# A change to a kernel

A Trainium2 kernel in raw Bass. Each change is traced through the code before it is run; then its result is given, and at the end why.

## The inputs

From the reference program:

~~~python
kernel_name = 'mk_adaln_ffn_d2_seqx_r4_bd91c2'
~~~

The reference program's inputs, by name, type and shape:

~~~text
x: float32 [128, 64, 1024]
cond_128: float32 [128, 128]
fside_S_0: float32 [64]
L0_cond_W0: float32 [128, 128]
L0_cond_b0: float32 [128]
L0_cond_W1: float32 [128, 128]
L0_cond_b1: float32 [128]
L0_cond_W2: float32 [128, 8]
L0_cond_b2: float32 [8]
L0_cond_weight: float32 [8, 64, 64, 1]
L0_cond_bias_k: float32 [8, 64]
L0_ffn_W_base: float32 [1024, 1024]
L0_ffn_b_base: float32 [1024]
L0_ffn_W_gate: float32 [8, 1024]
L0_ffn_W_thr: float32 [1, 1024]
L0_ffn_b_thr: float32 [1]
L0_ffn_A: float32 [8, 16, 1024]
L0_ffn_B: float32 [8, 1024, 16]
L1_cond_weight: float32 [64, 16, 9]
L1_cond_c_weight: float32 [64, 128]
L1_ffn_gate_w: float32 [8, 1024]
L1_ffn_base_w: float32 [1024, 1024]
L1_ffn_base_b: float32 [1024]
L1_ffn_lora_A: float32 [8, 16, 1024]
L1_ffn_lora_B: float32 [8, 1024, 16]
~~~

## The kernel

This version passes the check below. Parts that the changes do not touch are left out, as marked.

~~~python
import concourse.bass as bass
from concourse import mybir
from contextlib import ExitStack
F32 = mybir.dt.float32
F32R = mybir.dt.float32r
U32 = mybir.dt.uint32
ALU = mybir.AluOpType
ACT = mybir.ActivationFunctionType
AX = mybir.AxisListType
P = 128
C = 64
H = 1024
KT = H // P
HB = 512
E_, R_ = 8, 16
ER = E_ * R_
NAG = (ER + E_ + 2, ER + E_)
G, GC = 4, 16
TAPS, REACH = 9, 4
BR = 8
Q = H // BR
EIGHTHS = ((0, 3), (3, 6), (6, 8))
BANK0 = tuple(a * H // BR for a, _ in EIGHTHS)
UP_EIGHTHS = (0, 1, 2, 6, 3, 4, 5, 7)
BANKN = tuple((b - a) * H // BR for a, b in EIGHTHS)
NW = H + NAG[0]
BG = P // GC
SHIFT_ROWS = ((0, 112), (112, P - 1))
SHIFTS = 16 * len(SHIFT_ROWS)
STORE0 = 16 * (1 + BG)
# ... lines 31 to 39 stand in the diff
NC = 4
CH = H // NC
def bcast(ap, axis, n):
    v = ap.unsqueeze(axis)
    shape = list(v.shape)
    shape[axis] = n
    return v.broadcast_to(shape)
def build(nc, x, condw, condr, mixw, l0w, l0b, l0B, convw, l1w, l1b, l1B, out):
    NT = x.shape[0]
    STEPS = NT // P
    STORED0 = STORE0 * (STEPS // 2)
    x1 = nc.dram_tensor("x1_scratch", [NT, H], F32).ap()
    x1b = nc.dram_tensor("x1_block_scratch", [NT, H], F32).ap()
    rows = nc.dram_tensor("row_scratch", [2, STEPS, P], F32).ap()
    atts = nc.dram_tensor("att_scratch", [2, STEPS, MODES], F32).ap()
    with ExitStack() as ctx:
        def sb(name, shape, dt=F32):
            return ctx.enter_context(nc.sbuf_tensor(name, shape, dt))
        def sem(name):
            return ctx.enter_context(nc.semaphore(name))
        stage = sb("stage", [P, KT, NW])
        Whi, Wlo = sb("Whi", [P, KT, NW], F32R), sb("Wlo", [P, KT, NW], F32R)
        Bhi, Blo = sb("Bhi", [P, 2, H], F32R), sb("Blo", [P, 2, H], F32R)
        CT = sb("CT", [P, G, 2, 2, P], F32R)
        shifted = sb("shifted", [P, 2, HB])
        bias = sb("bias", [P, H])
        Xraw = sb("Xraw", [P, 2, H])
        Xhi, Xlo = sb("Xhi", [P, H], F32R), sb("Xlo", [P, H], F32R)
        Y = sb("Y", [P, H])
        Yhi, Ylo = sb("Yhi", [P, 2, H], F32R), sb("Ylo", [P, 2, H], F32R)
        res = sb("res", [P, 2, H])
        outb = sb("outb", [P, 2, H])
        row = sb("row", [P, 2, P])
        attb = sb("attb", [P, STEPS, MODES])
        mixbuf = sb("mixbuf", [P, 2, MODES * C])
        mixT, prod = (mixbuf[:, i, :].rearrange("p (k o) -> p k o", k=MODES) for i in range(2))
        side = mixbuf[:, :, :]
        agg = sb("agg", [P, C])
        M = sb("M", [P, 2, P], F32R)
# ... lines 79 to 90 left out
        diff, idxf, e2, s2, r2 = small[:, 1:2], small[:, 56:58], small[:, 58:59], small[:, 59:60], small[:, 60:61]
        hot2, hot12 = small[:, 24:32], small[:, 32:40]
        psB = ctx.enter_context(nc.psum_tensor("psB", [P, 6, HB], F32))
# ... lines 94 to 101 stand in the diff
        conds = outb[:, 1, 0:condw.shape[1]]
        w0s, emb, w1s = (conds[:, k * P:(k + 1) * P] for k in range(3))
        w2s, cws = conds[:, 3 * P:3 * P + MODES], conds[:, 3 * P + MODES:3 * P + MODES + C]
        b0s, b1s = conds[:, 456:457], conds[:, 457:458]
        condrs = Y[:, 2 * P:2 * P + condr.shape[0] - MODES * C]
# ... lines 107 to 113 left out
        arow, crow = outb[0:STEPS, 1, 768:896], outb[0:STEPS, 1, 896:1024]
        flat = stage[:, KT - 2:KT, :].rearrange("p k n -> p (k n)")
        b1raw = flat[:, 0:H]
        craw = flat[:, H:H + G * 2 * P].rearrange("p (g w n) -> p g w n", g=G, w=2)
        b0raw = outb[:, 0, :]
        cond_in, condr_in, mix_in = sem("cond_in"), sem("condr_in"), sem("mix_in")
        b0_in, bias_in = sem("b0_in"), sem("bias_in")
        w_in = [sem(f"w_in{k}") for k in range(KT)]
        l1s_in, conv_zero, conv_in = sem("l1s_in"), sem("conv_zero"), sem("conv_in")
        ident_zero, consts = sem("ident_zero"), sem("consts")
        mm_cond, act_cond, dve_cond = sem("mm_cond"), sem("act_cond"), sem("dve_cond")
        diag_zero, diag_in = sem("diag_zero"), sem("diag_in")
        row_copied, att_copied = sem("row_copied"), sem("att_copied")
        cond_out, att_in = sem("cond_out"), sem("att_in")
# ... lines 128 to 133 stand in the diff
        row_loaded = [sem(f"row_loaded{p}") for p in range(2)]
        stored = [sem(f"stored{p}") for p in range(2)]
        side_zero, side_out, side_in, y_sum = sem("side_zero"), sem("side_out"), [sem(f"side_in{h}") for h in range(2)], sem("y_sum")
        x_hi, x_lo = sem("x_hi"), sem("x_lo")
        prod_ready, agg_ready, m_hi, m_lo = sem("prod_ready"), sem("agg_ready"), sem("m_hi"), sem("m_lo")
        mixed, y_part, y_chunk, yhi_half, ylo_half = sem("mixed"), sem("y_part"), sem("y_chunk"), sem("yhi_half"), sem("ylo_half")
        base_done, ag_copied = sem("base_done"), sem("ag_copied")
        nmax_ready, exp_ready, gate0 = sem("nmax_ready"), sem("exp_ready"), sem("gate0")
        m8_ready, diff_ready, exp2_ready, gate1 = sem("m8_ready"), sem("diff_ready"), sem("exp2_ready"), sem("gate1")
        hw_ready, tr_done, ht_hi, ht_lo = sem("hw_ready"), sem("tr_done"), sem("ht_hi"), sem("ht_lo")
        wts_ready, up_done = sem("wts_ready"), sem("up_done")
        res_ready, rest_added, o_done = sem("res_ready"), sem("rest_added"), sem("o_done")
        def as_f32(ap):
            return ap.bitcast(F32)
        def run(eng, step):
# ... lines 149 to 152 left out
            for lay in range(2):
                first = lay * STEPS
                for n in range(PEELED[lay]):
                    peeled(first + n)
                with eng.Fori((first + PEELED[lay]) // 2, (first + STEPS) // 2 - 1) as j:
                    step(j, 0, lay, lay, lay, lay)
                    step(j, 1, lay, lay, lay, lay)
                peeled(first + STEPS - 2)
                peeled(first + STEPS - 1)
        def before(j, par):
            return (j, 0) if par else (j - 1, 1)
        def after(j, par):
            return (j + 1, 0) if par else (j, 1)
        block = ctx.enter_context(nc.Block())
        @block.sync
# ... lines 168 to 174 stand in the diff
                sp.dma_start(row[:, par, :], rows[layer, bass.ds(n - layer * STEPS, 1), :].rearrange("a t -> (a t)")
                             .partition_broadcast(P)).then_inc(row_loaded[par], 16)
            sp.dma_start(conds, condw).then_inc(cond_in, 16)
            sp.dma_start(Xraw[:, 0, 0:H], x[0:P, :]).then_inc(x_loaded[0], 16)
# ... lines 179 to 190 stand in the diff
            sp.dma_start(rows[0], arow).then_inc(cond_out, 16)
            sp.dma_start(rows[1], crow).then_inc(cond_out, 16)
            sp.wait_ge(cond_out, 48)
            for a in range(2):
                sp.dma_start(attb[a * C:(a + 1) * C, :, :].rearrange("p s k -> p (s k)"),
                             atts[a].rearrange("s k -> (s k)").partition_broadcast(C)).then_inc(att_in, 16)
            def conv_weights(rs):
                for r in rs:
                    to = craw[r * GC:(r + 1) * GC, :, :, :].rearrange("p g w (t o) -> p g w t o", o=GC)
                    t0, t1 = max(0, r - REACH), min(BR, r + REACH + 1)
                    u0 = t0 + REACH - r
                    sp.dma_start(to[:, :, 0, t0:t1, :], convw[:, :, u0:u0 + t1 - t0, :]).then_inc(conv_in, 16)
                    if r < REACH:
                        t0, t1, u0 = r + REACH, BR, 0
# ... lines 205 to 221 stand in the diff
                    for h in range(2):
# ... lines 223 to 244 stand in the diff
            def shift(j, par, h):
                m = 2 * j + par - STEPS
                sp.wait_ge(side_out, NC * m + NC)
                if isinstance(m, int) and m == 0:
                    sp.wait_ge(side_zero, 1)
                for p0, p1 in SHIFT_ROWS:
                    here, there = slice(p0, p1), slice(p0 + 1, p1 + 1)
                    src, dst = (there, here) if h else (here, there)
                    sp.dma_start(shifted[dst, h, :], side[src, h, :]).then_inc(side_in[h], 16)
            def store(j, par, layer):
                n = 2 * j + par
                sp.wait_ge(o_done, n + 1)
                to = x1 if layer == 0 else out
                sp.dma_start(to[bass.ds((n - layer * STEPS) * P, P), :], outb[:, par, :]).then_inc(stored[par], 16)
# ... lines 259 to 268 left out
        def _(pool):
# ... lines 270 to 272 left out
            pool.affine_select(out=ident[:, :], in_=ident[:, :], compare_op=ALU.not_equal, fill=1.0, base=0,
                               pattern=[[-1, P]], channel_multiplier=1).then_inc(consts, 1)
            for e in range(E_):
                last = pool.memset(iota[:, e:e + 1], float(e))
# ... lines 277 to 283 stand in the diff
                pieces = PIECES if layer == 0 else 1
                for i in range(pieces):
                    piece = slice(i * w // pieces, (i + 1) * w // pieces)
                    last = pool.tensor_tensor(Wlo[:, k, piece], stage[:, k, piece], as_f32(Whi[:, k, piece]),
                                              ALU.subtract)
                last.then_inc(w_loP, 1)
            def low_x(j, par, layer):
                n = 2 * j + par
                w = H // PIECES
# ... lines 293 to 314 stand in the diff
                    if isinstance(j, int) and n == STEPS:
                        pool.wait_ge(bias_in, 32)
                    pool.wait_ge(r_loaded[par], 16 * (j - STEPS // 2 + 1))
                    for i in range(PIECES):
                        piece = slice(i * H // PIECES, (i + 1) * H // PIECES)
                        last = pool.tensor_tensor(res[:, par, piece], res[:, par, piece], bias[:, piece], ALU.add)
                    last.then_inc(res_ready, 1)
            pool.wait_ge(bias_in, 16)
            residual(0, 0, 0)
            pool.wait_ge(mm_cond, 10)
            pool.wait_ge(cond_out, 48)
            residual(0, 1, 0)
            def step(j, par, lay0, lay, lay1, lay2):
                n = 2 * j + par
# ... lines 329 to 335 stand in the diff
                        split_lo(k, 1)
                if lay1 is not None and not (isinstance(j, int) and n == 0):
                    residual(*after(j, par), lay1)
                if isinstance(j, int) and n == 1:
                    pool.wait_ge(w_hi, KT)
                    pool.wait_ge(w_lo, len(LOW_W[0]))
# ... lines 342 to 347 stand in the diff
                    pool.tensor_tensor(CT[:, :, 1, :, :], craw, as_f32(CT[:, :, 0, :, :]), ALU.subtract)\
                        .then_inc(s_loP, 1)
# ... lines 350 to 371 stand in the diff
                nc.scalar.copy(M[C:P, 0, C:P], agg[C:P, :]).then_inc(m_hi, 1)
            def split_y(j, par, layer, halves):
                n = 2 * j + par
                if 0 in halves and not (isinstance(j, int) and j == 0):
                    act.wait_ge(base_done, n - 1)
                for h in halves:
                    if layer == 0:
                        act.wait_ge(y_chunk, NC * n + 2 * h + 2)
                    else:
                        act.wait_ge(y_sum, 2 * (n - STEPS) + h + 1)
                    nc.scalar.copy(Yhi[:, par, h * HB:(h + 1) * HB], Y[:, h * HB:(h + 1) * HB])\
                        .then_inc(yhi_half, 1)
            def copy_side(j, par, chunks):
                m = 2 * j + par - STEPS
                for c in chunks:
                    act.wait_ge(y_chunk, NC * (m + STEPS) + c + 1)
# ... lines 388 to 392 left out
                    bank = psT[:, c % 2, :].rearrange("p (b s t o) -> p b s t o", b=2, s=2, t=BR)
                    to = side.rearrange("p h (t b o) -> p b (h t) o", t=REACH, b=BG)
                    nc.scalar.copy(to[:, 2 * c:2 * c + 2], bank[:, :, 1]).then_inc(side_out, 1)
            def split_w(k, layer):
                act.wait_ge(w_in[k], 16 * (layer + 1))
                if layer:
                    if k < KT - 1:
                        act.wait_ge(base_tile, k + 1)
                    else:
                        act.wait_ge(base_done, STEPS)
                w = H + NAG[layer]
                nc.scalar.copy(Whi[:, k, 0:w], stage[:, k, 0:w]).then_inc(w_hi, 1)
            act.wait_ge(mm_cond, 1)
            nc.scalar.activation(h0, psG[:, 0:P], ACT.Gelu, bias=b0s).then_inc(act_cond, 1)
            act.wait_ge(mm_cond, 3)
            nc.scalar.activation(h1, psW[:, 0:P], ACT.Gelu, bias=b1s).then_inc(act_cond, 1)
            act.wait_ge(dve_cond, 2)
            for a in range(2):
                nc.scalar.activation(ex[:, a, :], lg[:, a, :], ACT.Exp, bias=nmx2[:, a:a + 1],
                                     accum_out=sum2[:, a:a + 1]).then_inc(act_cond, 1)
            high_x(0, 0, 0)
            act.wait_ge(consts, 3)
# ... lines 415 to 427 stand in the diff
            def step(j, par, lay0, lay, lay1, lay2):
                n = 2 * j + par
                last_of_0 = isinstance(j, int) and n == STEPS - 1
                if lay0 is not None:
                    weigh(*before(j, par), lay0)
                if lay1 == 0:
                    split_y(*after(j, par), 0, range(0, 1))
                    if lay2 is not None:
                        high_x(j + 1, par, lay2)
                    if lay0 is not None:
                        high_ht(*before(j, par))
                    split_y(*after(j, par), 0, range(1, 2))
# ... lines 440 to 488 left out
        def _(dve):
            def mixing_matrix(n):
                nc.vector.tensor_tensor(prod, mixT, bcast(attv(n), 2, C), ALU.mult)\
                    .then_inc(prod_ready, 1)
                dve.wait_ge(prod_ready, n + 1)
                if not (isinstance(n, int) and n == 0):
                    dve.wait_ge(m_hi, n)
                nc.vector.tensor_reduce(agg[:, :], prod.rearrange("p k o -> p o k"), AX.X, ALU.add)\
                    .then_inc(agg_ready, 1)
            def low_m(n):
                dve.wait_ge(agg_ready, n + 1)
                dve.wait_ge(m_hi, n + 1)
                nc.vector.tensor_tensor(M[0:C, 1, 0:C], agg[0:C, :], as_f32(M[0:C, 0, 0:C]), ALU.subtract)
                nc.vector.tensor_tensor(M[C:P, 1, C:P], agg[C:P, :], as_f32(M[C:P, 0, C:P]), ALU.subtract)\
                    .then_inc(m_lo, 1)
            def attv(n):
                if isinstance(n, int):
                    return att1 if n == 1 else attb[:, n, :]
                return attb[:, bass.ds(n, 1), :].rearrange("p a k -> p (a k)")
            def evacuate_y(j, par, layer, chunks):
                n = 2 * j + par
                if 0 in chunks and isinstance(n, int) and n < 2:
                    dve.wait_ge(row_copied, n + 1)
                elif 0 in chunks:
                    dve.wait_ge(row_loaded[par], 16 * j)
                for c in chunks:
                    h = c // 2
# ... lines 516 to 526 stand in the diff
                        y = Y[:, :].rearrange("p (t b o) -> p b t o", t=BR, b=BG)[:, 2 * c:2 * c + 2]
                        add = bcast(row[:, par, c * 2 * GC:(c + 1) * 2 * GC].rearrange("p (b o) -> p b o", b=2), 2, BR)
                        nc.vector.tensor_tensor(y, bank[:, :, 0], add, ALU.add).then_inc(y_chunk, 1)
            def add_shifted(j, par, h):
                m = 2 * j + par - STEPS
                dve.wait_ge(side_in[h], SHIFTS * (m + 1))
                dve.wait_ge(y_chunk, NC * (m + STEPS) + NC)
                y = Y[:, h * HB:(h + 1) * HB]
                nc.vector.tensor_tensor(y, shifted[:, h, :], y, ALU.add).then_inc(y_sum, 1)
            def split_y(j, par, layer, halves):
                n = 2 * j + par
                for h in halves:
                    dve.wait_ge(yhi_half, 2 * n + h + 1)
                    nc.vector.tensor_tensor(Ylo[:, par, h * HB:(h + 1) * HB], Y[:, h * HB:(h + 1) * HB],
                                            as_f32(Yhi[:, par, h * HB:(h + 1) * HB]), ALU.subtract)\
                        .then_inc(ylo_half, 1)
            def split_w(k, layer):
                dve.wait_ge(w_hi, KT * layer + k + 1)
                w = H + NAG[layer]
                nc.vector.tensor_tensor(Wlo[:, k, 0:w], stage[:, k, 0:w], as_f32(Whi[:, k, 0:w]), ALU.subtract)\
                    .then_inc(w_lo, 1)
# ... lines 548 to 553 left out
            def emit(j, par, layer):
# ... lines 555 to 560 left out
                to = outb[:, par, :].rearrange("p (r q) -> p r q" if layer == 0 else "p (q r) -> p r q", r=BR)
                for b, (r0, r1) in enumerate(EIGHTHS):
# ... lines 563 to 568 left out
                    last = nc.vector.tensor_tensor(
# ... lines 570 to 574 left out
            nc.vector.tensor_tensor(lg, psG[0:STEPS, 128:144].rearrange("p (a k) -> p a k", a=2),
                                    bcast(b2s[:, 0:E_], 1, 2), ALU.add).then_inc(dve_cond, 1)
            dve.wait_ge(dve_cond, 1)
            nc.vector.tensor_reduce(nmx2, lg, AX.X, ALU.max, negate=True).then_inc(dve_cond, 1)
            nc.vector.tensor_tensor(crow.rearrange("p (a o) -> p a o", a=2),
                                    psT[0:STEPS, 0, 0:P].rearrange("p (a o) -> p a o", a=2),
                                    bcast(cbs, 1, 2), ALU.add).then_inc(dve_cond, 1)
# ... lines 582 to 585 left out
            nc.vector.tensor_tensor(att, ex, bcast(rec2, 2, MODES), ALU.mult).then_inc(dve_cond, 1)
            dve.wait_ge(mix_in, 32)
            dve.wait_ge(mm_cond, 5)
            nc.vector.tensor_tensor(prod, mixT, bcast(att_banks[0], 2, C), ALU.mult).then_inc(prod_ready, 1)
            dve.wait_ge(mm_cond, 6)
            nc.vector.tensor_copy(att_turned, att_turned_bank).then_inc(dve_cond, 1)
            dve.wait_ge(prod_ready, 1)
            nc.vector.tensor_reduce(agg[:, :], prod.rearrange("p k o -> p o k"), AX.X, ALU.add).then_inc(agg_ready, 1)
            dve.wait_ge(mm_cond, 8)
# ... lines 595 to 613 stand in the diff
                nc.vector.tensor_reduce(nmax, logits, AX.X, ALU.max, negate=True).then_inc(nmax_ready, 1)
                dve.wait_ge(exp_ready, n + 1)
                nc.vector.tensor_scalar(den[:, 1:2], texp, 1.0, 8.0, ALU.add, ALU.mult).then_inc(gate0, 1)
                dve.wait_ge(gate0, g + 1)
                nc.vector.reciprocal(rec, den).then_inc(gate0, 1)
                dve.wait_ge(gate0, g + 2)
                nc.vector.tensor_scalar(adapted, eg, rec[:, 0:1], rec[:, 1:2], ALU.mult, ALU.subtract)\
                    .then_inc(gate0, 1)
                dve.wait_ge(gate0, g + 3)
                nc.vector.tensor_scalar(wrelu, adapted, 0.0, 0.0, ALU.max, ALU.add, accum_out=wsum).then_inc(gate0, 1)
                dve.wait_ge(gate0, g + 4)
                nc.vector.scalar_tensor_tensor(guard, wsum, 0.0, wsum, ALU.is_equal, ALU.add).then_inc(gate0, 1)
# ... lines 626 to 648 left out
            def weigh(j, par, layer):
                n = 2 * j + par
                w = NAG[layer]
                bank = psB[:, 3 * par + 2, BANKN[2]:BANKN[2] + w]
                dve.wait_ge(base_done, n + 1)
                nc.vector.tensor_copy(ag[:, 0:w], bank).then_inc(ag_copied, 1)
                (gates0 if layer == 0 else gates1)(j, par, bank[:, ER:ER + E_]).then_inc(wts_ready, 1)
# ... lines 656 to 659 left out
                nc.vector.tensor_tensor(hw[:, :].rearrange("p (e r) -> p e r", e=E_),
                                        ag[:, 0:ER].rearrange("p (e r) -> p e r", e=E_),
                                        bcast(wts, 2, R_), ALU.mult).then_inc(hw_ready, 1)
            def low_ht(j, par):
                n = 2 * j + par
                dve.wait_ge(ht_hi, n + 1)
                nc.vector.tensor_tensor(HTlo[:, :], turned(par), as_f32(HThi[:, :]), ALU.subtract).then_inc(ht_lo, 1)
            def step(j, par, lay0, lay, lay1, lay2):
                n = 2 * j + par
                last_of_0 = isinstance(j, int) and n == STEPS - 1
                if lay0 is not None:
                    weigh(*before(j, par), lay0)
# ... lines 672 to 686 stand in the diff
                    split_y(*after(j, par), 0, range(0, 1))
                    evacuate_y(*after(j, par), 0, range(3, NC))
                    if lay0 is not None:
                        low_ht(*before(j, par))
                        add_rest(*before(j, par))
                    split_y(*after(j, par), 0, range(1, 2))
                    if lay2 == 0:
                        low_m(n + 2)
                    if lay0 is not None:
                        emit(*before(j, par), lay0)
                elif last_of_0:
                    evacuate_y(*after(j, par), 1, range(NC))
# ... lines 699 to 731 left out
        def _(pe):
            mm = nc.tensor.matmul
            def mix(j, par, layer, c):
                n = 2 * j + par
                if c == 0:
                    pe.wait_ge(x_hi, n + 1)
                    pe.wait_ge(x_lo, n + 1)
                    if layer == 0:
                        pe.wait_ge(m_hi, n + 1)
                        pe.wait_ge(m_lo, n + 1)
                    elif isinstance(j, int) and n == STEPS:
                        pe.wait_ge(s_hi, 3)
                        pe.wait_ge(s_loP, 2)
                if layer == 1 and not (isinstance(j, int) and n == STEPS and c < 2):
                    pe.wait_ge(side_out, NC * (n - STEPS) + c - 1)
                elif not (isinstance(n, int) and n == 0 and c < 2):
                    pe.wait_ge(y_chunk, NC * n + c - 1)
                for t in range(2):
# ... lines 750 to 756 stand in the diff
                        hi, lo = (CT[:, k % G, s, :, :].rearrange("p w n -> p (w n)") for s in range(2))
                        mm(to, Xhi[:, xs], hi, start=True, stop=False)
                        mm(to, Xhi[:, xs], lo, start=False, stop=False)
                        last = mm(to, Xlo[:, xs], hi, start=False, stop=True)
                last.then_inc(mixed, 1)
            def base(j, par, layer, k, banks=range(3)):
                n = 2 * j + par
                if k % (KT // 2) == 0:
                    pe.wait_ge(yhi_half, 2 * n + 1 + 2 * k // KT)
# ... lines 766 to 772 stand in the diff
                yh, yl = Yhi[:, par, k * P:(k + 1) * P], Ylo[:, par, k * P:(k + 1) * P]
                for y, w in ((yh, Whi), (yh, Wlo), (yl, Whi)):
                    for b in banks:
                        cols = BANKN[b] + (NAG[layer] if b == 2 else 0)
                        last = mm(psB[:, 3 * par + b, 0:cols], y, w[:, k, BANK0[b]:BANK0[b] + cols],
                                  start=(k == 0 and y is yh and w is Whi), stop=(k == KT - 1 and y is yl))
                if isinstance(j, int) and n == STEPS - 1 and k < KT - 1:
                    last.then_inc(base_tile, 1)
                if k == KT - 1 and 2 in banks:
                    last.then_inc(base_done, 1)
            def turn(j, par):
# ... lines 784 to 787 left out
                mm(turned(par), hw[:, :], ident[:, :], start=True, stop=True, is_transpose=True).then_inc(tr_done, 1)
            def up(j, par, layer, banks=range(2)):
# ... lines 790 to 795 left out
                for y, w in ((HThi, Bhi), (HThi, Blo), (HTlo, Bhi)):
                    for b in banks:
                        last = mm(psB[:, 3 * par + b, :], y[:, :], w[:, layer, b * HB:(b + 1) * HB],
                                  start=False, stop=(y is HTlo), skip_group_check=True)
                last.then_inc(up_done, 1)
            pe.wait_ge(cond_in, 16)
            mm(psG[:, 0:P], w0s, emb, start=True, stop=True).then_inc(mm_cond, 1)
            for a in range(2):
                last = mm(psT[0:STEPS, 0, a * C:(a + 1) * C], emb[:, a * STEPS:(a + 1) * STEPS], cws,
                          start=True, stop=True)
            last.then_inc(mm_cond, 1)
            pe.wait_ge(act_cond, 1)
            mm(psW[:, 0:P], w1s, h0, start=True, stop=True).then_inc(mm_cond, 1)
            pe.wait_ge(act_cond, 2)
            for a in range(2):
                last = mm(psG[0:STEPS, 128 + a * E_:128 + (a + 1) * E_], h1[:, a * STEPS:(a + 1) * STEPS], w2s,
                          start=True, stop=True)
            last.then_inc(mm_cond, 1)
            pe.wait_ge(consts, 3)
# ... lines 815 to 821 stand in the diff
            def spread_att(n):
                for a in range(2):
                    last = mm(att_banks[n][a * C:(a + 1) * C, :], one_tile(n, C), att[:, a, :], start=True, stop=True)
                last.then_inc(mm_cond, 1)
            spread_att(0)
            mm(att_turned_bank, att_flat, ident[0:STEPS, 0:STEPS], start=True, stop=True).then_inc(mm_cond, 1)
            spread_att(1)
            pe.wait_ge(diag_in, 32)
# ... lines 830 to 845 stand in the diff
                    turn(*before(j, par))
                    for k in range(2):
                        base(j, par, lay, k, (0,))
                    up(*before(j, par), lay0)
                    for k in range(2, KT):
                        base(j, par, lay, k, (0,))
                    turn(j, par)
                    for k in range(2):
                        base(j, par, lay, k, (1,))
                    up(j, par, lay, (0,))
                    for k in range(2, KT):
# ... lines 857 to 863 stand in the diff
                        turn(*before(j, par))
                    for c in range(NC):
                        if k == mix_after[c] and lay1 is not None:
                            mix(*after(j, par), lay1, c)
                    if k == UP_AFTER[lay] and lay0 is not None:
# ... lines 869 to 907 left out
~~~

## The check

Each version is built for the chip and then run in the instruction-level simulator with its race detector on. The run must end, and the outputs must be finite and agree with the reference within bounds. A version can fail by a data race, a semaphore race, a deadlock, NaN or inf, wrong values, a read of memory that it has not written, or a refusal by the build. The simulator fills memory that was never written with NaN and refuses most reads of bytes that still belong to an earlier tile.

## Change 1, to the kernel above

~~~diff
--- before.py
+++ after.py
@@ -31,9 +31,11 @@
 MODES = 8
 MIX_AFTER = (0, 1, 2, 3)
 CONV_AFTER = (0, 1, 2, 2)
-MIX_AFTER_FIRST = (3, 4, 5, 6)
-LOW_W = ((3, 4, 5, 6, 7), (0, 2, 4, 6))
-LOW_W_POOL = ((0, 1, 2), (1, 3, 5, 7))
+MIX_AFTER_FIRST = (5, 6, 7, 8)
+MIX_AFTER_SECOND = (1, 2, 3, 4)
+LOW_W = ((2, 3, 4, 5, 6, 7), (0, 2, 4, 6))
+LOW_W_POOL = ((0, 1), (1, 3, 5, 7))
+SUMMED = 2
 PEELED = (4, 2)
 TURN_AFTER, UP_AFTER = (4, 2), (5, 3)
 PIECES = 4
@@ -94,8 +96,17 @@
         psT = ctx.enter_context(nc.psum_tensor("psT", [P, 2, HB], F32))
         psG, psW = psB[:, 0, :], psB[:, 1, :]
         att_banks, att_turned_bank = (psB[:, 3, 0:MODES], psB[:, 0, 256:256 + MODES]), psB[0:2 * MODES, 4, 0:STEPS]
-        arow_bank, row_banks = psB[0:STEPS, 5, 0:P], (psB[:, 2, 0:P], psB[:, 1, 256:256 + P])
+        arow_bank, row_banks = psB[0:STEPS, 5, 0:P], (psB[:, 2, 0:P], psB[:, 3, 256:256 + P])
         unread = psB[:, 5, 256:256 + P]
+        def x_tile(j, par):
+            return shifted[:, :, :].rearrange("p h n -> p (h n)") if isinstance(j, int) and 2 * j + par == 2 else Xraw[:, par, :]
+        def wait_for_x(eng, j, par):
+            if isinstance(j, int) and 2 * j + par == 2:
+                eng.wait_ge(x2_loaded, 16)
+            elif par or (isinstance(j, int) and j == 0):
+                eng.wait_ge(x_loaded[par], 16 * (j + 1))
+            else:
+                eng.wait_ge(x_loaded[par], 16 * j)
         def turned(par):
             return psB[:, 3 * par + 2, BANKN[2]:BANKN[2] + P]
         h0, h1 = Y[:, 0:P], Y[:, P:2 * P]
@@ -128,6 +139,7 @@
         w_hi, w_lo, w_loP = sem("w_hi"), sem("w_lo"), sem("w_loP")
         s_hi, s_lo, s_loP = sem("s_hi"), sem("s_lo"), sem("s_loP")
         base_tile = sem("base_tile")
+        x2_loaded = sem("x2_loaded")
         x_loaded = [sem(f"x_loaded{p}") for p in range(2)]
         g_loaded = [sem(f"g_loaded{p}") for p in range(2)]
         r_loaded = [sem(f"r_loaded{p}") for p in range(2)]
@@ -168,7 +180,9 @@
         def _(sp):
             def load_x(j, par, layer):
                 n = 2 * j + par
-                if layer == 0:
+                if isinstance(j, int) and n == 2:
+                    pass
+                elif layer == 0:
                     sp.dma_start(Xraw[:, par, 0:H], x[bass.ds(n * P, P), :]).then_inc(x_loaded[par], 16)
                 else:
                     sp.dma_start(Xraw[:, par, :], x1b[bass.ds((n - STEPS) * P, P), :]).then_inc(g_loaded[par], 16)
@@ -179,12 +193,12 @@
             def load_w(ks):
                 for k in ks:
                     sp.dma_start(stage[:, k, 0:NW - 1], l0w[k * P:(k + 1) * P, :]).then_inc(w_in[k], 16)
-            load_w(range(0, 3))
-            sp.dma_start(bias[:, :], l0b.partition_broadcast(P)).then_inc(bias_in, 16)
-            load_w(range(3, 4))
+            load_w(range(0, 4))
             sp.dma_start(Xraw[:, 1, 0:H], x[P:2 * P, :]).then_inc(x_loaded[1], 16)
             load_w(range(4, KT))
+            sp.dma_start(x_tile(1, 0), x[2 * P:3 * P, :]).then_inc(x2_loaded, 16)
             sp.dma_start(b0raw, l0B).then_inc(b0_in, 16)
+            sp.dma_start(bias[:, :], l0b.partition_broadcast(P)).then_inc(bias_in, 16)
             sp.wait_ge(dve_cond, 6)
             sp.dma_start(atts.rearrange("a s k -> s a k"), att).then_inc(cond_out, 16)
             sp.wait_ge(dve_cond, 8)
@@ -205,17 +219,35 @@
                     else:
                         t0, t1, u0 = 0, r - REACH + 1, BR + REACH - r
                     sp.dma_start(to[:, :, 1, t0:t1, :], convw[:, :, u0:u0 + t1 - t0, :]).then_inc(conv_in, 16)
+            def l1_weights(ks):
+                for k in ks:
+                    sp.dma_start(stage[:, k, 0:H + NAG[1]], l1w.rearrange("(p k) n -> p k n", p=P)[:, k, :])\
+                        .then_inc(w_in[k], 16)
             def step(j, par, lay0, lay, lay1, lay2):
                 n = 2 * j + par
                 if lay2 is not None:
-                    sp.wait_ge(x_hi, n + 1)
-                    sp.wait_ge(x_lo, n + 1)
-                    if lay == 0:
-                        sp.wait_ge(res_ready, n + 1)
+                    if not (isinstance(j, int) and n == 0):
+                        sp.wait_ge(x_hi, n + 1)
+                        sp.wait_ge(x_lo, n + 1)
+                        if lay == 0:
+                            sp.wait_ge(res_ready, n + 1)
                     sp.wait_ge(y_chunk, NC * n + NC)
                     if lay2 == 1:
                         sp.wait_ge(stored[par], STORE0 * (j - STEPS // 2 + 2))
                     load_x(j + 1, par, lay2)
+                if isinstance(j, int) and n == 2:
+                    sp.wait_ge(w_hi, KT)
+                    sp.wait_ge(w_lo, len(LOW_W[0]))
+                    sp.wait_ge(w_loP, len(LOW_W_POOL[0]))
+                    sp.dma_start(b1raw, l1B).then_inc(l1s_in, 16)
+                    sp.wait_ge(conv_zero, 1)
+                    conv_weights(range(0, BR // 2))
+                if isinstance(j, int) and n == 3:
+                    conv_weights(range(BR // 2, BR))
+                if isinstance(j, int) and n == STEPS - 2:
+                    sp.wait_ge(s_hi, 3)
+                    sp.wait_ge(s_loP, 2)
+                    l1_weights(range(KT - 2, KT))
                 if isinstance(j, int) and n == STEPS - 1:
                     sp.dma_start(bias[:, :], l1b.partition_broadcast(P)).then_inc(bias_in, 16)
                 if lay1 == 1:
@@ -223,22 +255,8 @@
                         shift(*after(j, par), h)
                 if lay0 is not None:
                     store(*before(j, par), lay0)
-                if isinstance(j, int) and n == 1:
-                    sp.wait_ge(w_hi, KT)
-                    sp.wait_ge(w_lo, len(LOW_W[0]))
-                    sp.wait_ge(w_loP, len(LOW_W_POOL[0]))
-                    sp.dma_start(b1raw, l1B).then_inc(l1s_in, 16)
-                    sp.wait_ge(conv_zero, 1)
-                    conv_weights(range(BR // 2))
-                if isinstance(j, int) and n == 2:
-                    conv_weights(range(BR // 2, BR))
-                if isinstance(j, int) and n in (3, STEPS - 2):
-                    if n > 3:
-                        sp.wait_ge(s_hi, 3)
-                        sp.wait_ge(s_loP, 2)
-                    for k in range(0, KT // 2) if n == 3 else range(KT // 2, KT):
-                        sp.dma_start(stage[:, k, 0:H + NAG[1]], l1w.rearrange("(p k) n -> p k n", p=P)[:, k, :])\
-                            .then_inc(w_in[k], 16)
+                if isinstance(j, int) and n == 3:
+                    l1_weights(range(0, KT - 2))
                 if lay1 == 1:
                     sp.dma_start(res[:, 1 - par, :], x1[bass.ds((n + 1 - STEPS) * P, P), :])\
                         .then_inc(r_loaded[1 - par], 16)
@@ -277,7 +295,6 @@
             last.then_inc(consts, 1)
             pool.memset(as_f32(M[:, :, :]), 0.0)
             pool.memset(stage[:, :, NW - 1:NW], 0.0).then_inc(consts, 1)
-            pool.memset(shifted[:, :, :], 0.0).then_inc(side_zero, 1)
             def split_lo(k, layer):
                 pool.wait_ge(w_hi, KT * layer + k + 1)
                 w = H + NAG[layer]
@@ -293,22 +310,24 @@
                 pool.wait_ge(x_hi, n + 1)
                 for i in range(PIECES):
                     piece = slice(i * w, (i + 1) * w)
-                    last = pool.tensor_tensor(Xlo[:, piece], Xraw[:, par, piece], as_f32(Xhi[:, piece]), ALU.subtract)
+                    last = pool.tensor_tensor(Xlo[:, piece], x_tile(j, par)[:, piece], as_f32(Xhi[:, piece]), ALU.subtract)
                 last.then_inc(x_lo, 1)
             low_x(0, 0, 0)
-            for k in LOW_W_POOL[0]:
-                split_lo(k, 0)
+            pool.wait_ge(ylo_half, 1)
+            split_lo(0, 0)
             low_x(0, 1, 0)
+            split_lo(1, 0)
+            low_x(1, 0, 0)
             def residual(j, par, layer):
                 n = 2 * j + par
                 if layer == 0:
-                    pool.wait_ge(x_loaded[par], 16 * (j + 1))
+                    wait_for_x(pool, j, par)
                     if not (isinstance(j, int) and j == 0):
                         pool.wait_ge(o_done, n - 1)
                     for i in range(PIECES):
                         r = slice(i * BR // PIECES, (i + 1) * BR // PIECES)
                         last = pool.tensor_tensor(res[:, par, :].rearrange("p (r q) -> p r q", r=BR)[:, r, :],
-                                                  Xraw[:, par, 0:H].rearrange("p (q r) -> p r q", r=BR)[:, r, :],
+                                                  x_tile(j, par).rearrange("p (q r) -> p r q", r=BR)[:, r, :],
                                                   bias[:, :].rearrange("p (r q) -> p r q", r=BR)[:, r, :], ALU.add)
                     last.then_inc(res_ready, 1)
                 else:
@@ -329,7 +348,7 @@
                 if isinstance(j, int) and n == STEPS - 1:
                     for k in range(1, KT // 2, 2):
                         split_lo(k, 1)
-                if lay2 is not None:
+                if lay2 is not None and not (isinstance(j, int) and n == 0):
                     low_x(j + 1, par, lay2)
                 if isinstance(j, int) and n == STEPS - 1:
                     for k in range(KT // 2 + 1, KT, 2):
@@ -342,6 +361,7 @@
                     pool.wait_ge(w_loP, len(LOW_W_POOL[0]))
                     pool.memset(craw, 0.0).then_inc(conv_zero, 1)
                 if isinstance(j, int) and n == 3:
+                    pool.memset(shifted[:, :, :], 0.0).then_inc(side_zero, 1)
                     pool.wait_ge(s_hi, 2)
                     pool.tensor_tensor(Blo[:, 1, :], b1raw, as_f32(Bhi[:, 1, :]), ALU.subtract).then_inc(s_loP, 1)
                     pool.wait_ge(s_hi, 3)
@@ -350,22 +370,22 @@
             run(pool, step)
         @block.scalar
         def _(act):
+            for a in range(2):
+                act.dma_start(mixT[a * C:(a + 1) * C, :, :], mixw).then_inc(mix_in, 16)
             act.dma_start(condrs, condr[MODES * C:].partition_broadcast(P)).then_inc(condr_in, 16)
             act.wait_ge(diag_zero, 1)
             for a in range(2):
                 act.dma_start(bias_diag[a * MODES:(a + 1) * MODES, a * C:(a + 1) * C],
                               condr[0:MODES * C].rearrange("(k o) -> k o", k=MODES)).then_inc(diag_in, 16)
-            for a in range(2):
-                act.dma_start(mixT[a * C:(a + 1) * C, :, :], mixw).then_inc(mix_in, 16)
             def high_x(j, par, layer):
                 n = 2 * j + par
                 if layer == 0:
-                    act.wait_ge(x_loaded[par], 16 * (j + 1))
+                    wait_for_x(act, j, par)
                 else:
                     act.wait_ge(g_loaded[par], 16 * (j - STEPS // 2 + 1))
                 if not (isinstance(n, int) and n == 0):
                     act.wait_ge(mixed, NC * n)
-                nc.scalar.copy(Xhi[:, :], Xraw[:, par, :]).then_inc(x_hi, 1)
+                nc.scalar.copy(Xhi[:, :], x_tile(j, par)).then_inc(x_hi, 1)
             def high_m(n):
                 act.wait_ge(agg_ready, n + 1)
                 nc.scalar.copy(M[0:C, 0, 0:C], agg[0:C, :])
@@ -415,13 +435,15 @@
             for k in range(2):
                 split_w(k, 0)
             high_m(0)
-            for k in range(2, 4):
+            split_y(0, 0, 0, range(0, 1))
+            split_w(2, 0)
+            split_y(0, 0, 0, range(1, 2))
+            split_w(3, 0)
+            high_x(0, 1, 0)
+            for k in range(4, 6):
                 split_w(k, 0)
-            split_y(0, 0, 0, range(2))
-            high_x(0, 1, 0)
-            split_w(4, 0)
             high_m(1)
-            for k in range(5, KT):
+            for k in range(6, KT):
                 split_w(k, 0)
             act.wait_ge(b0_in, 16)
             nc.scalar.copy(Bhi[:, 0, :], b0raw).then_inc(s_hi, 1)
@@ -516,11 +538,15 @@
                     dve.wait_ge(mixed, NC * n + c + 1)
                     if not (isinstance(n, int) and n == 0):
                         dve.wait_ge(yhi_half, 2 * n + (h - 1 if layer == 0 else 0))
-                    if layer == 0:
+                    if layer == 0 and isinstance(n, int) and n < SUMMED:
+                        bank = psT[:, c % 2, :].rearrange("p (b s n) -> p b s n", b=2, s=2)
+                        y = Y[:, c * CH:(c + 1) * CH].rearrange("p (b n) -> p b n", b=2)
+                        nc.vector.tensor_tensor(y, bank[:, :, 0, :], bcast(row[:, par, :], 1, 2), ALU.add).then_inc(y_chunk, 1)
+                    elif layer == 0:
                         bank = psT[:, c % 2, :].rearrange("p (b s n) -> p b s n", b=2, s=2)
                         y = Y[:, c * CH:(c + 1) * CH].rearrange("p (b n) -> p b n", b=2)
                         nc.vector.tensor_tensor(y, bank[:, :, 0, :], bcast(row[:, par, :], 1, 2), ALU.add).then_inc(y_part, 1)
-                        dve.wait_ge(y_part, NC * n + c + 1)
+                        dve.wait_ge(y_part, NC * (n - SUMMED) + c + 1)
                         nc.vector.tensor_tensor(y, bank[:, :, 1, :], y, ALU.add).then_inc(y_chunk, 1)
                     else:
                         bank = psT[:, c % 2, :].rearrange("p (b s t o) -> p b s t o", b=2, s=2, t=BR)
@@ -595,19 +621,20 @@
             nc.vector.tensor_copy(arow, arow_bank).then_inc(dve_cond, 1)
             nc.vector.tensor_copy(att1, att_banks[1]).then_inc(att_copied, 1)
             low_m(0)
-            for n in range(2):
+            def copy_row(n):
                 dve.wait_ge(mm_cond, 9 + n)
                 nc.vector.tensor_copy(row[:, n, :], row_banks[n]).then_inc(row_copied, 1)
+            copy_row(0)
             evacuate_y(0, 0, 0, range(2))
             split_y(0, 0, 0, range(1))
             evacuate_y(0, 0, 0, range(2, NC))
             split_y(0, 0, 0, range(1, 2))
+            copy_row(1)
             dve.wait_ge(att_copied, 1)
             mixing_matrix(1)
+            split_w(2, 0)
+            low_m(1)
             split_w(3, 0)
-            low_m(1)
-            for k in range(4, 6):
-                split_w(k, 0)
             def gates0(j, par, logits):
                 n = 2 * j + par
                 g = 6 * n
@@ -672,15 +699,21 @@
                 if isinstance(j, int) and n == 1:
                     dve.wait_ge(s_hi, 1)
                     nc.vector.tensor_tensor(Blo[:, 0, :], b0raw, as_f32(Bhi[:, 0, :]), ALU.subtract).then_inc(s_lo, 1)
-                if lay1 == 0:
-                    if isinstance(j, int) and n == 0:
-                        evacuate_y(0, 1, 0, range(0, 1))
-                        split_w(6, 0)
-                        evacuate_y(0, 1, 0, range(1, 2))
-                        split_w(7, 0)
-                        dve.wait_ge(att_in, 32)
-                    else:
-                        evacuate_y(*after(j, par), 0, range(0, 2))
+                if isinstance(j, int) and n == 0:
+                    evacuate_y(0, 1, 0, range(0, 2))
+                    split_w(4, 0)
+                    evacuate_y(0, 1, 0, range(2, 3))
+                    split_y(0, 1, 0, range(0, 1))
+                    split_w(5, 0)
+                    evacuate_y(0, 1, 0, range(3, NC))
+                    split_w(6, 0)
+                    split_y(0, 1, 0, range(1, 2))
+                    split_w(7, 0)
+                    dve.wait_ge(att_in, 32)
+                    mixing_matrix(2)
+                    low_m(2)
+                elif lay1 == 0:
+                    evacuate_y(*after(j, par), 0, range(0, 2))
                     if lay2 == 0:
                         mixing_matrix(n + 2)
                     evacuate_y(*after(j, par), 0, range(2, 3))
@@ -750,7 +783,11 @@
                     to = psT[:, c % 2, t * 2 * P:(t + 1) * 2 * P]
                     k = 2 * c + t
                     xs = slice(k * P, (k + 1) * P)
-                    if layer == 0:
+                    if layer == 0 and isinstance(n, int) and n < SUMMED:
+                        mm(to[:, 0:P], Xhi[:, xs], M[:, 0, :], start=True, stop=False)
+                        mm(to[:, 0:P], Xhi[:, xs], M[:, 1, :], start=False, stop=False)
+                        last = mm(to[:, 0:P], Xlo[:, xs], M[:, 0, :], start=False, stop=True)
+                    elif layer == 0:
                         mm(to, Xhi[:, xs], M[:, :, :].rearrange("p s n -> p (s n)"), start=True, stop=False)
                         last = mm(to[:, 0:P], Xlo[:, xs], M[:, 0, :], start=False, stop=True)
                     else:
@@ -766,7 +803,7 @@
                     pe.wait_ge(ylo_half, 2 * n + 1 + 2 * k // KT)
                 if k == 0 and not (isinstance(j, int) and j == 0):
                     pe.wait_ge(o_done, n - 1)
-                if isinstance(j, int) and n in (0, STEPS):
+                if isinstance(j, int) and n == STEPS:
                     pe.wait_ge(w_hi, KT * layer + k + 1)
                     sem, order = (w_lo, LOW_W) if k in LOW_W[layer] else (w_loP, LOW_W_POOL)
                     pe.wait_ge(sem, layer * len(order[0]) + order[layer].index(k) + 1)
@@ -815,7 +852,7 @@
             def keep_busy(times):
                 for _ in range(times):
                     mm(unread, ident[:, :], ident[:, :], start=True, stop=True)
-            keep_busy(4)
+            keep_busy(3)
             pe.wait_ge(dve_cond, 6)
             def one_tile(n, cols):
                 return ident[0:STEPS, n:n + 1].broadcast_to([STEPS, cols])
@@ -830,16 +867,40 @@
             pe.wait_ge(dve_cond, 7)
             mm(arow_bank, att_turned, bias_diag, start=True, stop=True).then_inc(mm_cond, 1)
             pe.wait_ge(dve_cond, 8)
-            for n in range(2):
-                mm(row_banks[n], one_tile(n, P), arow, start=True, stop=True).then_inc(mm_cond, 1)
-            keep_busy(5)
+            mm(row_banks[0], one_tile(0, P), arow, start=True, stop=True).then_inc(mm_cond, 1)
+            keep_busy(1)
             for c in range(NC):
                 mix(0, 0, 0, c)
-                if c:
-                    keep_busy(1)
+            mm(row_banks[1], one_tile(1, P), arow, start=True, stop=True).then_inc(mm_cond, 1)
             keep_busy(2)
+            def first_base(k, low):
+                if not low:
+                    if k % (KT // 2) == 0:
+                        pe.wait_ge(yhi_half, 1 + 2 * k // KT)
+                        pe.wait_ge(ylo_half, 1 + 2 * k // KT)
+                    pe.wait_ge(w_hi, k + 1)
+                elif k in LOW_W[0]:
+                    pe.wait_ge(w_lo, LOW_W[0].index(k) + 1)
+                else:
+                    pe.wait_ge(w_loP, LOW_W_POOL[0].index(k) + 1)
+                yh, yl = Yhi[:, 0, k * P:(k + 1) * P], Ylo[:, 0, k * P:(k + 1) * P]
+                for y, w in ((yh, Wlo),) if low else ((yh, Whi), (yl, Whi)):
+                    for b in range(3):
+                        cols = BANKN[b] + (NAG[0] if b == 2 else 0)
+                        last = mm(psB[:, b, 0:cols], y, w[:, k, BANK0[b]:BANK0[b] + cols],
+                                  start=(k == 0 and y is yh and not low), stop=(k == KT - 1 and low))
+                if low and k == KT - 1:
+                    last.then_inc(base_done, 1)
             def step(j, par, lay0, lay, lay1, lay2):
-                first = isinstance(j, int) and j == 0 and par == 0
+                n = 2 * j + par
+                if isinstance(j, int) and n == 0:
+                    for k in range(2 * KT):
+                        first_base(k % KT, k >= KT)
+                        for c in range(NC):
+                            if k == MIX_AFTER_FIRST[c]:
+                                mix(0, 1, 0, c)
+                    return
+                second = isinstance(j, int) and n == 1
                 if lay1 is None:
                     for k in range(KT):
                         base(j, par, lay, k, (2,))
@@ -857,7 +918,7 @@
                         base(j, par, lay, k, (1,))
                     up(j, par, lay, (1,))
                     return
-                mix_after = MIX_AFTER_FIRST if first else CONV_AFTER if lay1 == 1 else MIX_AFTER
+                mix_after = MIX_AFTER_SECOND if second else CONV_AFTER if lay1 == 1 else MIX_AFTER
                 for k in range(KT):
                     base(j, par, lay, k)
                     if k == TURN_AFTER[lay] and lay0 is not None:
~~~

### Trace

1. Hunks in order.
 - Constants: `MIX_AFTER_FIRST`, new `MIX_AFTER_SECOND`, `LOW_W`, `LOW_W_POOL`, `SUMMED = 2`.
 - `row_banks[1]` moves from bank 1 to bank 3; `x_tile` and `wait_for_x` put tile 2 in `shifted`; sem `x2_loaded` is new.
 - SP: `load_x` skips tile 2, bias loads later, conv and l1 weights move.
 - Pool: the `shifted` memset moves to n = 3; `split_lo(0,0)`, `split_lo(1,0)` and `low_x(1,0)` are reordered.
 - ACT: mix DMAs come first; the prologue is reordered.
 - DVE: one-add evacuation for n < 2, `copy_row`, split order, a special step 0.
 - PE: three narrow matmuls for n < 2, `first_base`, `keep_busy` counts, and the `base` waits now only at `n == STEPS`.

2. Low-weight counters. DVE runs `split_w(2)`, `split_w(3)`, then 4, 5, 6, 7 in step 0, matching `LOW_W[0]` indices 0..5. Pool runs 0 then 1. At `n == STEPS`, `base` waits `w_lo` from 6 + index + 1 and `w_loP` from 2 + index + 1, which fit the new lengths. Pool and SP wait for 6 and 2 through `len(...)`.

3. Bank 3 for `row_banks[1]`. Its earlier content, `att_banks[0]`, is read by DVE before `dve_cond` 7, and PE waits 7 and 8. The new matmul raises `mm_cond` to 10 and `copy_row(1)` waits for 10. The next bank 3 write is `base(0,1)`, which waits `yhi_half >= 3`. That needs `y_chunk` 6, made by DVE after `copy_row(1)`. Bank 2's reader `copy_row(0)` and bank 0's reader of `att_banks[1]` both precede `ylo_half` 1, which `first_base` awaits. Bank 5 is rewritten by `keep_busy(1)` only after `dve_cond` 8, the `arow` copy. No collision is found.

4. Is tile 2 in `shifted` ordered? SP writes 1024 fp32 per partition and raises `x2_loaded` to 16. Readers are ACT `high_x(1,0)`, Pool `low_x(1,0)` after `x_hi >= 3`, and Pool `residual(1,0)` after its own `wait_for_x`. The memset at n = 3 is ordered after both Pool reads, because `residual(2,0)` before it waits `x_loaded[0]` 32, a load that SP issues only after `res_ready` 3; ACT's read is covered by `x_hi` 3. The first shift DMA waits `side_zero`. The rows that the shifts do not write therefore hold zero.

5. Counts on `x_loaded[0]`. Tile 0 gives 16; tile 2 gives nothing; tile 4 gives 32. `wait_for_x` at j = 2, par 0 asks 16*2 = 32; a middle j asks 16*j, also right. Parity 1 asks 16*(j+1): tile 1 is 16, tile 3 is 32. In `load_x`, does `pass` also drop the row load? The `row[:, par, :]` DMA stands after the branch, so `row_loaded[0]` gets 16 for n = 2, as `16 * j` requires. The old row 0 was read by `y_chunk` 4, which SP awaits at n = 0.

6. Overwriting Xraw. At SP n = 1, `x_hi`, `x_lo`, `res_ready` >= 2 guard tile 1 before tile 3 lands. At n = 2 the same waits at 3 cover tile 0 before tile 4. The skipped waits at n = 0 protected a load that no longer exists.

7. Deadlock by hand, prologue. Pool: `low_x(0,0)`, then `ylo_half` 1. PE mixes tile 0, DVE evacuates 0 and 1, ACT runs `split_y` half 0 after `high_m(0)`, and DVE gives `ylo_half` 1. DVE evacuates 2 and 3, ACT splits half 1 on `y_chunk` 4, DVE finishes half 1. PE has issued row 1 after `mix(0,0,0,3)`, which needs only `y_chunk` 2, so `copy_row(1)` proceeds. `mixing_matrix(1)` needs `m_hi` 1. ACT's `high_x(0,1)` needs `mixed` 4, then `high_m(1)` needs `agg_ready` 2; DVE `split_w(2)` needs only `w_hi` 3, and `low_m(1)` needs `m_hi` 2. All are met.

8. Step 0. PE k = 5 needs `w_hi` 6, then mix c = 0 needs `x_lo` 2 and `m_lo` 2, both available. c = 1 follows k = 6 with `y_chunk` 4; c = 2 follows k = 7 with `y_chunk` 5; c = 3 follows k = 8, whose low pass needs `w_loP` 1, with `y_chunk` 6. DVE evacuates 0, 1, then `split_w(4)`, then 2. ACT `split_y(0,1)` half 0 waits `y_chunk` 6; DVE then splits it and evacuates 3 on `mixed` 8. ACT `high_x(1,0)` waits `mixed` 8, then half 1 gives `yhi_half` 4 for DVE. PE low passes 2..7 need `w_lo` 1..6, coming from DVE without a reverse dependence. Pool's early `low_x(1,0)` needs only `x_hi` 3, and nobody in that path waits for a residual. No cycle.

9. Does `high_m(2)` overwrite M while PE reads it? ACT has waited `mixed` 8 in `high_x(1,0)`. `high_m(1)` is covered by `agg_ready` 2, which DVE gives after waiting `mixed` 4. The exact ACT place of `high_m(2)` is left out; the shown order puts it after half 1 or later, and DVE's `mixing_matrix(2)` waits only `m_hi` 2.

10. `first_base` arithmetic. High passes give Yhi·Whi and Ylo·Whi, low passes Yhi·Wlo: the same three terms as `base`. `start` is true only at k = 0, yh, high; `stop` at the last low pass. No other matmul uses banks 0..2 in between; the mixes write `psT`. The Trainium skill's PSUM page says a `first_mm` clears its whole bank, so an intruding start there would be fatal; row 1's start is in bank 3 and is issued before. `base_done` becomes 1 once. `base` at n = 1 needs no weight wait, since PE has waited for every piece.

11. Narrow mix, n < 2. Xhi·Mhi, Xhi·Mlo, Xlo·Mhi land in `to[:, 0:P]`. The t = 1 start clears bits of the finished t = 0 group, but its data stays. The evacuation reads only s = 0 and adds the row; n = 2 returns to both halves. `y_part` starts at n = 2 with target 4*(n-2)+c+1, matching. Both branches test the same integer n. `psT` reuse is guarded by `y_chunk` NC*n+c-1.

12. Late loads. `b1raw` and conv weights at SP n = 2 follow waits for all of stage's readers and `conv_zero`. The second conv half at n = 3 waits for `y_chunk` 16 and `res_ready` 4; Pool makes the latter after `o_done` 2, which the old placement awaited in its store too. So the chain for ACT's hidden `conv_in` wait is longer by Pool's work after `o_done` 2, but no cycle appears. Stage 0..5 are reloaded at n = 3, clear of `flat`, which covers only 6 and 7; those two wait for `s_hi` 3 and `s_loP` 2. Each `w_in[k]` reaches 32.

13. `bias` loads before SP's `dve_cond` wait, so Pool's `bias_in` 16 is reachable. `mixT` moved earlier writes a buffer whose printed readers wait `mix_in` 32. `arow`, read late by row 1's matmul, lies in `outb` parity 1, overwritten only by `emit(0,1)`, long after.

14. Weighing: no fault was met. The riskiest new access is tile 2 in `shifted`, closed by `x_hi >= 3` and Pool's wait for `x_loaded[0]` 32 before the memset, then `side_zero`. What remains is the hidden ACT code. The forecast is a pass.

Verdict before the run: it passes the check (chance of passing: 86 in 100).

### Result

The version passed the check. It also gave the right result on a Trainium2 chip.

## Why change 1 passed

A near version failed with a data race:

~~~text
PsumBankConflict: PSUM bank conflict (core 0): DVE READ(psB) and the earlier PE WRITE(psB) both use PSUM bank 1, partitions 0-31, and nothing orders them: the earlier instruction is PE instruction #61 and engine DVE is only synchronized with PE instructions through #42.
Prior Instruction I-2389 :  PE Matmult out=[dt.float32@psB_set+512:[[3072, 128], [1, 384]]] in=[dt.float32r@Whi_set+2708:[[9296, 128], [1, 384]], dt.float32r@Ylo_set+256:[[2048, 128], [1, 128]]] start_tensor_calc=False stop_tensor_calc=False tile_size=(128, 128) tile_position=(0, 0) 
[cut]
~~~

From that version to this one:

~~~diff
--- before.py
+++ after.py
@@ -97,5 +97,5 @@
         psG, psW = psB[:, 0, :], psB[:, 1, :]
         att_banks, att_turned_bank = (psB[:, 3, 0:MODES], psB[:, 0, 256:256 + MODES]), psB[0:2 * MODES, 4, 0:STEPS]
-        arow_bank, row_banks = psB[0:STEPS, 5, 0:P], (psB[:, 2, 0:P], psB[:, 1, 256:256 + P])
+        arow_bank, row_banks = psB[0:STEPS, 5, 0:P], (psB[:, 2, 0:P], psB[:, 3, 256:256 + P])
         unread = psB[:, 5, 256:256 + P]
         def x_tile(j, par):
~~~

The tightest place is the move of row 1's product. PE now issues `row_banks[1]` after the mixes of tile 0. DVE runs `copy_row(1)` only after both halves of `split_y` for tile 0, but the first half's `ylo_half` 1 is all that PE's first base passes need from DVE. PE can therefore be writing banks 0 to 2 while that copy is pending.

The near version kept row 1 in `psB[:, 1, 256:256 + P]`. Its message names a PE write to bank 1 with `Ylo_set+256` and `Whi_set+2708`. That is k = 2, since 2*1162 + 384 = 2708, in the high pass of `first_base`. The DVE read is likely `copy_row(1)`; the message does not print it. DVE was synchronized with PE through #42 only, and the write is #61.

`psB[:, 3, 256:256 + P]` avoids this. Bank 3's next writer is the base of tile 1, which waits `yhi_half` 3. ACT raises that after `y_chunk` 6, which DVE produces after `copy_row(1)`. Row 0 may stay in bank 2, because `copy_row(0)` precedes `ylo_half` 1. The rule that unordered accesses of two engines must not share a bank comes from the message. The Trainium skill's PSUM page puts it per bank and 32-partition quadrant.

The trace in hindsight. The forecast was right. Step 3 decided it: `yhi_half >= 3` needs `y_chunk` 6, which follows `copy_row(1)`. It proved bank 3 safe but did not ask why bank 1 would have failed.

Step 12 is false in "b1raw and conv weights at SP n = 2 follow waits for all of stage's readers and `conv_zero`": the `b1raw` DMA is issued before `sp.wait_ge(conv_zero, 1)`; only the conv weights follow that wait. The two use disjoint columns of `flat`, so the outcome stands.

Step 9 rested on left-out ACT lines for the place of `high_m(2)`, and step 14 left that code open. The simulator pass and the correct chip run settle that doubt for the runs made.

To carry over. When a PSUM product and its copy are moved later in a prologue, find the next matmul that writes that bank and check that one of its waits can be met only after the copy.
